# A change to a kernel

A Trainium2 kernel in raw Bass. Each change is traced through the code before it is run; then its result is given, and at the end why.

## The inputs

The reference program's inputs, by name, type and shape:

~~~text
x: float32 [32, 64, 256]
ctx_1024: float32 [32, 1601, 256]
mask_BxSxS2_bk0: bool [32, 64, 1601]
L0_xattn_Wq: float32 [256, 256]
L0_xattn_Wk: float32 [256, 256]
L0_xattn_Wv: float32 [256, 256]
L0_attn_in_proj_w: float32 [1024, 256]
L0_attn_conv_w: float32 [512, 4]
L0_attn_conv_b: float32 [512]
L0_attn_x_proj_w: float32 [33, 512]
L0_attn_A_log: float32 [512, 16]
L0_attn_D_param: float32 [512]
L0_attn_dt_w: float32 [512, 1]
L0_attn_dt_b: float32 [512]
L0_attn_out_w: float32 [256, 512]
L0_attn_ln_g: float32 [512]
L0_attn_ln_b: float32 [512]
L0_ffn_gate_weight: float32 [8, 256]
L0_ffn_shared_gate_up: float32 [1876, 256]
L0_ffn_shared_down: float32 [256, 938]
L0_ffn_experts_gate_up: float32 [8, 1876, 256]
L0_ffn_experts_down: float32 [8, 256, 938]
~~~

## The kernel

This version passes the check below. Parts that the changes do not touch are left out, as marked.

~~~python
from contextlib import ExitStack
import numpy as np
import concourse.bass as bass
from concourse import mybir
F32 = mybir.dt.float32
BF16 = mybir.dt.bfloat16
F16 = mybir.dt.float16
U8 = mybir.dt.uint8
U32 = mybir.dt.uint32
ALU = mybir.AluOpType
ACT = mybir.ActivationFunctionType
AX = mybir.AxisListType
P = 128
BATCH, SEQ, DIM = 32, 64, 256
TOKENS = BATCH * SEQ
TILES = TOKENS // P
HALVES = DIM // P
CTX = 1601
KROWS = CTX // P
KREST = CTX - KROWS * P
KT = KROWS + 1
INNER, STATE, TAPS = 512, 16, 4
Q = INNER // P
CHUNK = 512
CHUNKS = TOKENS // CHUNK
CB = CHUNK // SEQ
# ... lines 27 to 30 left out
SLOTS = 256
# ... lines 32 to 41 left out
def build(nc, x, ctx_rows, mask_t, wq, wk, wv_t, in_w_t, conv_w, conv_b, bc_w_t, dt_row_t, a_log,
# ... lines 43 to 55 left out
    with keep:
        xres = sb(keep, "xres", [P, TILES, DIM])
# ... lines 58 to 63 left out
        banks = [keep.enter_context(nc.psum_tensor(f"bank{i}", [P, 512], F32)) for i in range(8)]
# ... lines 65 to 67 left out
        def layernorm(tag, stack, before=None):
# ... lines 69 to 73 left out
            def vector(dve):
                for i in range(TILES):
                    if before:
                        before(dve, i)
                    dve.bn_stats(stats[:, i, :], xres[:, i, :]).then_inc(stats_done, 1)
# ... lines 79 to 82 left out
                dve.reciprocal(rstd[:, :], rstd[:, :]).then_inc(rstd_done, 1)
                dve.wait_ge(rstd_done, 1)
                for i in range(TILES):
                    dve.tensor_scalar(xn[:, i, :], xres[:, i, :], meanvar[:, i, 0:1], rstd[:, i:i + 1],
                                      ALU.subtract, ALU.mult).then_inc(xn_ready, 1)
# ... lines 88 to 107 left out
        with att:
            qk = [sb(att, f"qk_{n}", [P, HALVES, TOKENS], F16) for n in ("hi", "lo")]
            wv_sb = sb(att, "wv_sb", [P, HALVES, DIM])
            with ExitStack() as first:
# ... lines 112 to 123 left out
                with nc.Block() as block:
                    @block.sync
                    def _(sp):
                        for c in range(4):
                            sp.dma_start(xres[:, c * nx:(c + 1) * nx, :],
# ... lines 129 to 139 left out
                    def _(dve):
# ... lines 141 to 143 left out
                        for n in range(HALVES * CHUNKS):
                            h, c = n % HALVES, n // HALVES
                            dve.wait_ge(qk_hi, n + 1)
                            dve.tensor_tensor(qk[1][:, h, c * CHUNK:(c + 1) * CHUNK], banks[4 + n % 4][:, :],
                                              qk[0][:, h, c * CHUNK:(c + 1) * CHUNK], ALU.subtract).then_inc(qk_lo, 1)
                    @block.scalar
                    def _(act):
# ... lines 151 to 155 left out
                        for n in range(HALVES * CHUNKS):
                            h, c = n % HALVES, n // HALVES
                            act.wait_ge(qk_done, n + 1)
                            act.copy(qk[0][:, h, c * CHUNK:(c + 1) * CHUNK], banks[4 + n % 4][:, :]).then_inc(qk_hi, 1)
                    @block.tensor
                    def _(pe):
# ... lines 162 to 171 left out
                        for n in range(HALVES * CHUNKS):
# ... lines 173 to 175 left out
                            for k in range(HALVES):
                                mm = pe.matmul(banks[4 + n % 4][:, :], wqk[:, k, h * P:(h + 1) * P],
                                               xnT[:, k, c * CHUNK:(c + 1) * CHUNK],
                                               start=(k == 0), stop=(k == HALVES - 1))
                            mm.then_inc(qk_done, 1)
            with ExitStack() as st:
# ... lines 182 to 220 left out
                def wait(engine, semaphore, n):
                    if not (isinstance(n, int) and n <= 0):
                        engine.wait_ge(semaphore, n)
# ... lines 224 to 234 left out
                def copied(engine, base, c, g):
# ... lines 236 to 238 left out
                    wait(engine, s_, base * len(by) + c * len(by) + by.index(g) + 1 if exists(base, c) else 0)
                with nc.Block() as block:
                    @block.sync
                    def _(sp):
                        def load(base, c):
                            n, m = c % RAW, c % NAT
                            first = (base + c) * CTX
                            rows, rest = bass.ds(first, KROWS * P), bass.ds(first + KROWS * P, KREST)
                            wait(sp, nat_lo_a, base + c - 1)
                            wait(sp, nat_lo_b, base + c - 1)
                            sp.dma_start(raw[n][:, 0:KROWS, :],
                                         ctx_rows[rows, :].rearrange("(p t) d -> p t d", t=KROWS)).then_inc(ctx_in[n], 16)
                            sp.dma_start(mask_words[m][:, 0:KROWS, :],
                                         mask_t[rows, :].rearrange("(p t) q -> p t q", t=KROWS)).then_inc(ctx_in[n], 16)
# ... lines 253 to 261 left out
                    def _(dve):
# ... lines 263 to 278 left out
                        def sums(base, c, n):
# ... lines 280 to 282 left out
                            dve.tensor_reduce(rowsum[c % TWO][:, a:b], sc[c % TWO][:, a:b, :], AX.X, ALU.add).then_inc(s_sum, 1)
                            dve.wait_ge(s_sum, k)
                            dve.reciprocal(rowinv[c % TWO][:, a:b], rowsum[c % TWO][:, a:b]).then_inc(s_inv, 1)
                        def low(base, c, n):
                            a, b = PARTS[n]
                            dve.wait_ge(p_hi, 2 * base + 2 * c + n + 1)
                            dve.scalar_tensor_tensor(pr[c % TWO][1][:, a:b, :], sc[c % TWO][:, a:b, :], P_SCALE,
                                                     pr[c % TWO][0][:, a:b, :], ALU.mult, ALU.subtract).then_inc(p_lo, 1)
                        def turned_out(base, c, groups):
                            for g in groups:
                                a, b = GROUPS[g]
                                if g == 0:
                                    wait(dve, s_done, 2 * base + 2 * c - 2)
# ... lines 296 to 299 left out
                        def step(base, half, c):
# ... lines 301 to 306 left out
                            if c % 2 == 1 and exists(base, c - 3):
                                i = half + c // 2 - 1
                                dve.wait_ge(o_done, i + 1)
                                rows = xres[:, bass.ds(i, 1), :].rearrange("p o d -> p (o d)")
                                dve.tensor_tensor(rows, rows, OB[:, 0:DIM], ALU.add).then_inc(o_added, 1)
# ... lines 312 to 333 left out
                        dve.tensor_tensor(xres[:, i, :], xres[:, i, :], OB[:, 0:DIM], ALU.add).then_inc(o_added, 1)
                    @block.gpsimd
                    def _(pool):
# ... lines 337 to 342 left out
                        def normalize(base, c, n):
# ... lines 344 to 346 left out
                            pool.tensor_tensor(view, view, rowinv[c % TWO][:, a:b].unsqueeze(2).broadcast_to([P, b - a, SEQ]),
                                               ALU.mult).then_inc(p_full, 1)
# ... lines 349 to 362 left out
                    def _(act):
                        def copy_scores(base, c, n):
                            a, b = PARTS[n]
                            act.wait_ge(s_done, 2 * base + 2 * c + n + 1)
                            wait(act, p_lo, 2 * base + 2 * c - 2)
# ... lines 368 to 374 left out
                        def high(base, c, n):
                            a, b = PARTS[n]
                            act.wait_ge(p_full, 2 * base + 2 * c + n + 1)
                            wait(act, pv_done, base + c - 1)
                            act.mul(pr[c % TWO][0][:, a:b, :], sc[c % TWO][:, a:b, :], P_SCALE).then_inc(p_hi, 1)
                        def rows_hi(base, half, c, tiles, done):
                            a, b = tiles
                            act.wait_ge(ctx_in[c % RAW], 64 * half + 64 * (c // 2) + 64)
                            wait(act, pv_done, base + c - 3)
# ... lines 384 to 389 left out
                        def step(base, half, c):
# ... lines 391 to 408 left out
                            if exists(base, c - 1):
                                d = c - 1
                                pair = half + d // 2
                                act.wait_ge(pv_done, base + d + 1)
                                if d % 2 == 0:
                                    wait(act, o_done, pair - 1)
# ... lines 415 to 419 left out
                    def _(pe):
                        PASSES = ((0, 0), (0, 1), (1, 0))
                        def scores(base, c):
                            copied(pe, base, c, NG - 1)
                            copied(pe, base, c, BY_ACT[-1])
                            wait(pe, s_copied, 2 * base + 2 * c)
                            for n, (a, b) in enumerate(PARTS):
                                for t in range(a, b):
                                    i = 0
                                    for h in range(HALVES):
                                        for cp, qp in PASSES:
                                            mm = pe.matmul(SB[n][:, (t - a) * SEQ:(t - a + 1) * SEQ],
                                                           ctxT[c % TWO][:, t * HALVES + h, cp, :],
                                                           qk[qp][:, h, bass.ds((base + c) * SEQ, SEQ)],
# ... lines 434 to 447 left out
                        def weigh(base, c):
                            pe.wait_ge(p_lo, 2 * base + 2 * c + 2)
                            wait(pe, pv_copied, base + c)
# ... lines 451 to 458 left out
                        def project(i, n):
                            pe.wait_ge(pv_copied, 2 * i + 2)
                            wait(pe, o_added, i)
# ... lines 462 to 478 left out
        with ExitStack() as st:
# ... lines 480 to 482 left out
            bc_w = sb(st, "bc_w", [P, Q, 2 * STATE])
            dt_row = sb(st, "dt_row", [P, Q, P])
            a_neg = sb(st, "a_neg", [P, Q, STATE])
# ... lines 486 to 493 left out
            sel = sb(st, "sel", [6 * STATE, 2 * STATE, P // 2], U32)
# ... lines 495 to 497 left out
            loads = [(in_w, in_w_t.rearrange("(h p) e -> p h e", p=P)),
                     (cw, conv_w.rearrange("(q p) k -> p q k", p=P)), (cb, conv_b.rearrange("(q p) -> p q", p=P)),
                     (bc_w, bc_w_t.rearrange("(q p) n -> p q n", p=P)),
# ... lines 501 to 506 left out
            with nc.Block() as block:
# ... lines 508 to 514 left out
                def _(dve):
# ... lines 516 to 518 left out
                    for q in range(Q):
                        dve.tensor_scalar(d_diag[:, q, :], ident[:, :], dpar[:, q:q + 1], None, ALU.mult).then_inc(small_set, 1)
# ... lines 521 to 532 left out
            xb = sb(st, "xb", [P, Q, CHUNK])
            sz = sb(st, "sz", [P, Q, CHUNK])
            dt = sb(st, "dt", [P, 2, Q, CHUNK])
            xdt = sb(st, "xdt", [P, 2, Q, CHUNK])
            yc = sb(st, "yc", [P, Q, CHUNK])
            sq = sb(st, "sq", [P, Q, CHUNK])
            y_inv = sb(st, "y_inv", [P, CHUNK])
            bc_parts = sb(st, "bc_parts", [6 * STATE, 2, CHUNK], BF16)
            bc_mid = sb(st, "bc_mid", [2 * STATE, CHUNK], BF16)
            bc_rest = sb(st, "bc_rest", [2 * STATE, CHUNK])
            b_sb = [sb(st, f"b_sb{s}", [P, CHUNK]) for s in range(2)]
            dA = [sb(st, f"dA{s}", [P, Q, CB, SEQ]) for s in range(2)]
            u = [sb(st, f"u{s}", [P, Q, CHUNK]) for s in range(4)]
            sel16 = sel[:, :, :].bitcast(BF16)
            CC, BB, WORK, YY = banks[0:2], banks[2], banks[3], banks[4:8]
# ... lines 548 to 550 left out
            z_done, z_copied, z_silu = sem("z_done"), sem("z_copied"), sem("z_silu")
            conv_part, conv_done, xb_ready = sem("conv_part"), sem("conv_done"), sem("xb_ready")
            dt_done, bc_done = sem("dt_product_done"), sem("bc_product_done")
            dt_abs, dt_relu = sem("dt_abs"), sem("dt_relu")
            dt_z, dt_w, dt_r, dt_log = sem("dt_z"), sem("dt_one_plus_z"), sem("dt_rounding"), sem("dt_log")
            dt_log1p, dt_ready, xdt_ready = sem("dt_log1p"), sem("dt_ready"), sem("xdt_ready")
            part_step, parts_ready = sem("bc_part_step"), sem("bc_parts_ready")
# ... lines 558 to 561 left out
            mean_done, yc_ready, sq_ready, var_done = sem("mean_done"), sem("yc_ready"), sem("sq_ready"), sem("var_done")
            ystd, yrstd, ynorm, yaff, yfin = sem("y_std"), sem("y_rstd"), sem("y_norm"), sem("y_affine"), sem("y_final")
            op_done, op_added = sem("out_proj_done"), sem("out_proj_added")
            def wait(engine, semaphore, n):
                if not (isinstance(n, int) and n <= 0):
                    engine.wait_ge(semaphore, n)
            def steps(engine, step):
                step(-1, False, True, False)
                step(0, True, True, False)
                with engine.Fori(1, CHUNKS - 1) as c:
                    step(c, True, True, True)
                step(CHUNKS - 1, True, False, True)
                step(CHUNKS, False, False, True)
            def of(c, q):
                return (slice(None), bass.ds((c % 2) * Q + q, 1), slice(None))
            def flat(view):
                return view.rearrange("p o l -> p (o l)")
            def all_of(buffer, c):
                return buffer[:, bass.ds(c % 2, 1), :, :].rearrange("p s q l -> p (s q) l")
            dt_flat, xdt_flat = (v[:, :, :, :].rearrange("p s q l -> p (s q) l") for v in (dt, xdt))
            with nc.Block() as block:
                @block.tensor
                def _(pe):
                    def spread(c, n):
                        m = STATE * c + n
                        if n == 0:
                            pe.wait_ge(parts_ready, c + 1)
                        wait(pe, hc_ready, Q * m - Q)
                        wait(pe, b_copied, m)
                        parts = bc_parts[:, bass.ds(c % 2, 1), :].rearrange("k o l -> k (o l)")
                        pe.matmul(BB[:, :], sel16[:, n, :], parts, start=True, stop=True).then_inc(b_done, 1)
                        pe.matmul(CC[n % 2][:, :], sel16[:, n + STATE, :], parts, start=True, stop=True).then_inc(c_done, 1)
                    def gather(c, n):
                        m = STATE * c + n
                        for q in range(Q):
                            pe.wait_ge(hc_ready, Q * m + q + 1)
                            pe.matmul(YY[q][:, :], ident[:, :], u[n % 4][:, q, :], start=False, stop=(n == STATE - 1),
                                      skip_group_check=True).then_inc(hc_used, 1)
                    def skip(c):
                        pe.wait_ge(xb_ready, Q * c + Q)
                        for q in range(Q):
                            wait(pe, y_copied, Q * c - Q + q + 1)
                            pe.matmul(YY[q][:, :], d_diag[:, q, :], xb[:, q, :], start=True, stop=False,
                                      skip_group_check=True).then_inc(dx_done, 1)
                    def in_proj(c, k, done):
                        for h in range(HALVES):
                            mm = pe.matmul(WORK[:, :], in_w[:, h, k * P:(k + 1) * P],
                                           xnT[:, h, bass.ds(c * CHUNK, CHUNK)], start=(h == 0), stop=(h == HALVES - 1))
                        mm.then_inc(done, 1)
                    def channels(weight, rows, values):
                        for q in range(Q):
                            mm = pe.matmul(WORK[0:rows, :], weight(q), values[:, q, :], start=(q == 0), stop=(q == Q - 1))
                        return mm
                    def out_proj(c, pair):
                        for t in range(2 * pair, 2 * pair + 2):
                            for q in range(Q):
                                mm = pe.matmul(WORK[:, t % 2 * DIM:(t % 2 + 1) * DIM], yc[:, q, t * P:(t + 1) * P],
                                               out_w[:, q, :], start=(q == 0), stop=(q == Q - 1))
                        mm.then_inc(op_done, 1)
                    def step(c, core, pre, post):
                        for n in range(STATE):
                            if core:
                                if n == 0:
                                    skip(c)
                                gather(c, n)
                            if n < STATE - 2 and core:
                                spread(c, n + 2)
                            if n >= STATE - 2 and pre:
                                spread(c + 1, n + 2 - STATE)
                            if pre and n < Q:
                                if n > 0:
                                    pe.wait_ge(in_copied, Q * c + Q + n)
                                in_proj(c + 1, n, in_done)
                            if post and n == 4:
                                if pre:
                                    pe.wait_ge(in_copied, Q * c + 2 * Q)
                                pe.wait_ge(y_copied, Q * c)
                                channels(lambda q: mean_w[:, :], P, yc).then_inc(mean_done, 1)
                            if pre and n == 5:
                                if post:
# ... lines 642 to 655 stand in the diff
                                if n == 8:
                                    pe.wait_ge(ystd, c)
                                else:
                                    pe.wait_ge(z_copied, Q * c - Q + n - 8)
                                in_proj(c - 1, Q + n - 8, z_done)
                            if post and n == 13:
                                pe.wait_ge(z_copied, Q * c)
                                pe.wait_ge(yfin, Q * c)
                                out_proj(c - 1, 0)
                            if post and n == 14:
                                pe.wait_ge(op_added, 2 * c - 1)
                                out_proj(c - 1, 1)
                    pe.wait_ge(small_set, 1 + Q)
                    steps(pe, step)
                @block.scalar
                def _(act):
                    def states(c, n):
                        m = STATE * c + n
                        act.wait_ge(b_done, m + 1)
                        wait(act, xs_ready, Q * m - Q)
                        act.copy(b_sb[n % 2][:, :], BB[:, :]).then_inc(b_copied, 1)
                        if n == 0:
                            act.wait_ge(dt_ready, Q * c + Q)
                        wait(act, h_ready, Q * m - Q)
                        act.sem_inc(act_turn, 1)
                        for q in range(Q):
                            act.activation(dA[n % 2][:, q, :, 1:SEQ],
                                           flat(dt_flat[of(c, q)]).rearrange("p (b l) -> p b l", l=SEQ)[:, :, 1:SEQ],
                                           ACT.Exp, scale=a_neg[:, q, n:n + 1]).then_inc(dA_ready, 1)
                    def step(c, core, pre, post):
                        for n in range(STATE):
                            if post and n == 0:
                                for q in range(Q):
                                    act.wait_ge(hc_used, Q * (STATE * c - 1) + q + 1)
                                    act.copy(yc[:, q, :], YY[q][:, :]).then_inc(y_copied, 1)
                            if n == 0 and core:
                                states(c, 1)
                            elif n < STATE - 1 and core:
                                states(c, n + 1)
                            elif n == STATE - 1 and pre:
                                states(c + 1, 0)
                            if pre and 1 <= n <= Q:
                                q = n - 1
                                act.wait_ge(in_done, Q * c + Q + n)
                                wait(act, conv_done, Q * c + n)
                                act.copy(xpad[:, q, :, TAPS - 1:PADDED],
                                         WORK[:, :].rearrange("p (b l) -> p b l", l=SEQ)).then_inc(in_copied, 1)
                            if pre and n == 5:
# ... lines 704 to 710 stand in the diff
                                act.sem_inc(act_turn, 1)
                                for q in range(Q):
                                    act.activation(flat(xdt_flat[of(c + 1, q)]), WORK[:, :], ACT.Abs, bias=dtb[:, q:q + 1],
# ... lines 714 to 736 stand in the diff
                                for q in range(Q):
                                    act.wait_ge(ynorm, Q * c - Q + q + 1)
                                    act.activation(yc[:, q, :], yc[:, q, :], ACT.Identity, bias=lnb[:, q:q + 1],
                                                   scale=lng[:, q:q + 1]).then_inc(yaff, 1)
                            if post and n == 12:
                                act.wait_ge(z_copied, Q * c)
                                act.activation(sz[:, :, :], sz[:, :, :], ACT.Silu).then_inc(z_silu, 1)
                    act.wait_ge(padded, 3)
                    steps(act, step)
                @block.vector
                def _(dve):
                    dve.memset(xpad[:, :, :, 0:TAPS - 1], 0.0).then_inc(padded, 1)
                    for s in range(2):
                        dve.memset(dA[s][:, :, :, 0:1], 0.0).then_inc(padded, 1)
                    def scans(c, n):
                        m = STATE * c + n
                        for q in range(Q):
                            dve.wait_ge(dA_ready, Q * m + q + 1)
                            dve.wait_ge(xs_ready, Q * m + q + 1)
                            dve.tensor_tensor_scan(u[n % 4][:, q, :], dA[n % 2][:, q, :, :].rearrange("p b l -> p (b l)"),
                                                   u[n % 4][:, q, :], 0.0, ALU.mult, ALU.add).then_inc(h_ready, 1)
                    def times_c(c, n):
                        m = STATE * c + n
                        dve.wait_ge(c_done, m + 1)
                        for q in range(Q):
                            dve.wait_ge(h_ready, Q * m + q + 1)
                            dve.tensor_tensor(u[n % 4][:, q, :], u[n % 4][:, q, :], CC[n % 2][:, :], ALU.mult).then_inc(hc_ready, 1)
                    def convolve(c, q):
                        dve.wait_ge(in_copied, Q * c + q + 1)
                        row = xb[:, q, :].rearrange("p (b l) -> p b l", l=SEQ)
                        if q == 0:
                            wait(dve, dx_done, Q * c)
                            wait(dve, xdt_ready, Q * c)
                        dve.tensor_scalar(row, xpad[:, q, :, 0:SEQ], cw[:, q, 0:1], cb[:, q:q + 1],
                                          ALU.mult, ALU.add).then_inc(conv_part, 1)
                        for k in range(1, TAPS):
                            dve.wait_ge(conv_part, (Q * c + q) * (TAPS - 1) + k)
                            dve.scalar_tensor_tensor(row, xpad[:, q, :, k:k + SEQ], cw[:, q, k:k + 1], row,
                                                     ALU.mult, ALU.add).then_inc(conv_part if k < TAPS - 1 else conv_done, 1)
                    def split(c):
                        dve.wait_ge(bc_done, c + 1)
                        wait(dve, c_done, STATE * c - STATE)
                        bank = WORK[0:2 * STATE, :]
                        hi, mid, lo = (bc_parts[2 * STATE * k:2 * STATE * (k + 1), bass.ds(c % 2, 1), :].rearrange("k o l -> k (o l)")
                                       for k in range(3))
                        base = 5 * c
                        dve.tensor_copy(hi, bank).then_inc(part_step, 1)
                        dve.wait_ge(part_step, base + 1)
                        dve.tensor_tensor(bc_rest[:, :], bank, hi, ALU.subtract).then_inc(part_step, 1)
                        dve.wait_ge(part_step, base + 2)
                        dve.tensor_copy(bc_mid[:, :], bc_rest[:, :]).then_inc(part_step, 1)
                        dve.wait_ge(part_step, base + 3)
                        dve.tensor_copy(mid, bc_mid[:, :]).then_inc(part_step, 1)
# ... lines 790 to 795 stand in the diff
                                scans(c, n)
                            if post and n == 5:
# ... lines 798 to 816 stand in the diff
                                    dve.wait_ge(var_done, c)
                                wait(dve, dt_log1p, Q * c + Q)
# ... lines 819 to 841 stand in the diff
                    def states(c, n):
                        m = STATE * c + n
                        if n == 0:
                            pool.wait_ge(xdt_ready, Q * c + Q)
                        pool.wait_ge(b_copied, m + 1)
                        wait(pool, hc_used, Q * (m - 3))
                        pool.sem_inc(pool_turn, 1)
                        for q in range(Q):
                            pool.tensor_tensor(u[n % 4][:, q, :], flat(xdt_flat[of(c, q)]), b_sb[n % 2][:, :],
                                               ALU.mult).then_inc(xs_ready, 1)
                    def step(c, core, pre, post):
                        for n in range(STATE):
                            if n < STATE - 1 and core:
                                states(c, n + 1)
                            if n == STATE - 1 and pre:
                                states(c + 1, 0)
                            if pre and 10 <= n < 10 + Q:
                                q = n - 10
                                log1p, step_q = flat(xdt_flat[of(c + 1, q)]), flat(dt_flat[of(c + 1, q)])
                                pool.wait_ge(dt_log, c + 2)
                                pool.sem_inc(pool_turn, 1)
                                pool.tensor_tensor(log1p, sq[:, q, :], log1p, ALU.subtract).then_inc(dt_log1p, 1)
                                pool.wait_ge(dt_relu, Q * c + Q + q + 1)
                                pool.wait_ge(dt_log1p, Q * c + Q + q + 1)
                                pool.sem_inc(pool_turn, 1)
                                pool.tensor_tensor(step_q, step_q, log1p, ALU.add).then_inc(dt_ready, 1)
                    steps(pool, step)
        end_of_stage()
        with ExitStack() as st:
            X = EXPERTS
            gate_w = sb(st, "gate_w", [P, HALVES, X])
            consts = sb(st, "consts", [P, 2 * SLOT_TILES + X])
            tri = sb(st, "tri", [P, P])
            ones = sb(st, "ones", [P, P])
            pos_u = [sb(st, f"pos{k}", [P, TILES], U32) for k in range(TOPK)]
            share = [sb(st, f"share{k}", [P, TILES]) for k in range(TOPK)]
            eid_u = sb(st, "eid_u", [P, SLOT_TILES], U32)
            xh = [sb(st, f"xn_{n}", [P, HALVES, TOKENS], F16) for n in ("hi", "lo")]
            raw = [sb(st, f"raw_gu{h}", [P, 2 * FG * FP]) for h in range(HALVES)] + [sb(st, "raw_down", [FP, FG, DIM])]
            gu = [[sb(st, f"gu_{n}{w}", [P, HALVES, 2 * FG * FP], F16) for n in ("hi", "lo")] for w in range(2)]
            down = [[sb(st, f"down_{n}{w}", [FP, FG, DIM], F16) for n in ("hi", "lo")] for w in range(2)]
            consts_in, xsplit = sem("router_constants_in"), sem("xn_split")
            positions, eids_ready, one_set = sem("slots_known"), sem("slot_experts_known"), sem("ones_set")
            raw_in = [sem(f"raw_in{k}") for k in range(3)]
            w_hi = [sem(f"weights_hi{k}") for k in range(3)]
            w_lo = [sem(f"weights_lo{k}") for k in range(3)]
            scattered = sem("rows_scattered")
            small_st = ExitStack()
            vec, sca, ten, ln_copied = layernorm("c", small_st)
            xn = ten_rows[0]
            wide_ = [P, TILES, X]
            probs = sb(small_st, "probs", wide_)
            hot = [sb(small_st, f"hot{k}", wide_) for k in range(TOPK)]
            work = sb(small_st, "work", wide_)
            chosen = sb(small_st, "chosen", wide_)
            slot_of = sb(small_st, "slot_of", wide_)
            lmax = sb(small_st, "lmax", [P, TILES])
            top = sb(small_st, "top", [P, TILES, 8])
            topi = sb(small_st, "topi", [P, TILES, 8], U32)
            topf = sb(small_st, "topf", [P, TILES, 8])
            shifted = sb(small_st, "shifted", [P, X, TILES])
            carry = sb(small_st, "carry", [P, X, TILES])
            before = sb(small_st, "before", [P, X, TILES])
# ... lines 905 to 915 left out
            def load_raw(sp, k, row):
                if k < HALVES:
                    sp.dma_start(raw[k][:, :], gu_t[bass.ds(row * DIM + k * P, P), :]).then_inc(raw_in[k], 16)
                else:
                    sp.dma_start(raw[2][:, :, :], down_t[bass.ds(row * FG * FP, FG * FP), :]
                                 .rearrange("(g p) d -> p g d", p=FP)).then_inc(raw_in[2], 16)
            with nc.Block() as block:
# ... lines 923 to 933 left out
                def _(pool):
                    pool.wait_ge(positions, 1)
                    for t in range(TILES):
                        for k in range(TOPK):
                            pool.indirect_dma_start(out=xs_rows, out_offset=bass.IndirectOffsetOnAxis(ap=pos_u[k][:, t:t + 1], axis=0),
# ... lines 939 to 964 left out
                def _(dve):
# ... lines 966 to 981 left out
                    do(dve.tensor_reduce(lmax[:, :], probs[:, :, :], AX.X, ALU.add))
                    do(dve.reciprocal(lmax[:, :], lmax[:, :]))
                    do(dve.tensor_tensor(probs[:, :, :], probs[:, :, :], wide(lmax[:, :]), ALU.mult))
# ... lines 985 to 991 left out
                    do(dve.tensor_tensor(lmax[:, :], top[:, :, 0], top[:, :, 1], ALU.add))
                    do(dve.tensor_scalar(lmax[:, :], lmax[:, :], 1e-8, None, ALU.add))
                    do(dve.reciprocal(lmax[:, :], lmax[:, :]))
                    nums = consts[:, 0:X].unsqueeze(1).broadcast_to(wide_)
                    for k in range(TOPK):
                        do(dve.tensor_tensor(share[k][:, :], top[:, :, k], lmax[:, :], ALU.mult))
                        do(dve.tensor_tensor(hot[k][:, :, :], nums, wide(topf[:, :, k]), ALU.is_equal))
                    dve.tensor_tensor(chosen[:, :, :], hot[0][:, :, :], hot[1][:, :, :], ALU.add).then_inc(chosen_ready, 1)
# ... lines 1000 to 1008 left out
                    do(dve.tensor_tensor_scan(before[:, :, :].rearrange("p e t -> p (e t)"),
                                              carry[:, :, :].rearrange("p e t -> p (e t)"),
                                              shifted[:, :, :].rearrange("p e t -> p (e t)"), 0.0, ALU.mult, ALU.add))
                    do(dve.tensor_tensor(count[:, :], before[:, :, TILES - 1], totals[:, :, TILES - 1], ALU.add))
                    do(dve.tensor_tensor(cmp[:, 0:X, :], count[:, :].unsqueeze(2).broadcast_to([P, X, X]),
                                         consts[:, 2 * SLOT_TILES:].unsqueeze(1).broadcast_to([P, X, X]), ALU.is_gt))
                    do(dve.tensor_reduce(tiles_of[:, :], cmp[:, 0:X, :], AX.X, ALU.add))
                    do(dve.tensor_copy(tiles_sh[:, 1:X], tiles_of[:, 0:X - 1]))
                    do(dve.tensor_tensor_scan(first_tile[:, :], ones_x[:, :], tiles_sh[:, :], 0.0, ALU.mult, ALU.add))
                    do(dve.tensor_tensor(end_tile[:, :], first_tile[:, :], tiles_of[:, :], ALU.add))
                    do(dve.tensor_tensor(slot_of[:, :, :], ranks, before[:, :, :].rearrange("p e t -> p t e"), ALU.add))
                    do(dve.tensor_scalar(first_tile[:, :], first_tile[:, :], float(SLOTS), None, ALU.mult))
                    do(dve.tensor_tensor(slot_of[:, :, :], slot_of[:, :, :], first_tile[:, :].unsqueeze(1).broadcast_to(wide_), ALU.add))
                    for k in range(TOPK):
                        do(dve.tensor_tensor(work[:, :, :], slot_of[:, :, :], hot[k][:, :, :], ALU.mult))
                        do(dve.tensor_reduce(lmax[:, :], work[:, :, :], AX.X, ALU.add))
# ... lines 1025 to 1029 left out
                    do(dve.tensor_reduce(eid[:, :], cmp[:, :, :], AX.X, ALU.add))
                    do(dve.tensor_scalar(eid[:, :], eid[:, :], float(X - 1), 1.0, ALU.min, ALU.add))
                    dve.tensor_copy(eid_u[:, :], eid[:, :]).then_inc(eids_ready, 1)
                    dve.wait_ge(eids_ready, 1)
                    for k in range(HALVES):
                        dve.wait_ge(w_hi[k], 1)
                        dve.scalar_tensor_tensor(gu[0][1][:, k, :], raw[k][:, :], GU_SCALE, gu[0][0][:, k, :],
                                                 ALU.mult, ALU.subtract).then_inc(w_lo[k], 1)
# ... lines 1038 to 1091 left out
            with nc.Block() as block:
                @block.sync
                def _(sp):
                    def load_rows(j, p):
                        sp.dma_start(xs_in_sb[p][:, :, :], xs_rows[bass.ds(j * SLOTS, SLOTS), :]
                                     .rearrange("(t p) d -> p t d", p=P)).then_inc(xs_in[p], 16)
                    def window(m, half, p, u, w, kind, prev, nxt, opens, static):
                        def expert(unit):
                            return sp.value_load(eid_u[0:1, bass.ds(unit - 1, 1)], min_val=1, max_val=EXPERTS)
# ... lines 1101 to 1115 left out
                    for c in range(2):
# ... lines 1117 to 1121 left out
                        sp.dma_start(out[c * half * P:(c + 1) * half * P, :].rearrange("(i p) d -> p i d", p=P),
                                     xres[:, c * half:(c + 1) * half, :]).then_inc(stored, 16)
                    sp.wait_ge(stored, 32)
                @block.tensor
                def _(pe):
                    def wait(semaphore, n):
                        if not (isinstance(n, int) and n <= 0):
                            pe.wait_ge(semaphore, n)
                    def turn(c, p):
                        pe.wait_ge(xs_in[p], 16 * c + 16)
                        wait(xs_lo[p], c)
# ... lines 1133 to 1137 left out
                    def hidden(m, half, p, u, w, kind, opens):
# ... lines 1139 to 1141 left out
                        if kind == "slot":
                            pe.wait_ge(xs_lo[p], slot_tiles_to(half, p) + 1)
                            rows = [x[:, :, :] for x in xsT[p]]
                        else:
                            at = (m if m < E0 else m - SLOT_TILES) * SLOTS
                            rows = [x[:, :, at:at + SLOTS] for x in xh]
                        for g in range(PAIRS_F):
                            b = g % 2
                            wait(h32_ready[b], 2 * m + g // 2)
                            for bank, off in ((GB[b], 0), (UB[b], FG * FP)):
                                for f in range(2):
                                    col = off + (2 * g + f) * FP
                                    n = 0
                                    for h in range(HALVES):
                                        for wp, xp in PASSES:
                                            mm = pe.matmul(bank[0:FP, f * SLOTS:(f + 1) * SLOTS], gu[w][wp][:, h, col:col + FP],
                                                           rows[xp][:, h, :], start=(n == 0), stop=(n == 3 * HALVES - 1))
                                            n += 1
                            mm.then_inc(g_done[b], 1)
                    def project(m, p, u, w):
# ... lines 1162 to 1164 left out
                        for t in range(2):
                            wait(d_taken[t], m)
# ... lines 1167 to 1183 left out
                def _(act):
                    def wait(semaphore, n):
                        if not (isinstance(n, int) and n <= 0):
                            act.wait_ge(semaphore, n)
# ... lines 1188 to 1193 left out
                    def take(m, half, p):
                        for t in range(2):
                            act.wait_ge(d_done[t], m + 1)
                            if t == 0:
                                wait(ys_out[p], 16 * slot_tiles_to(half, p))
                            act.mul(ysb[p][:, t, :], DB[t][:, 0:DIM], 1.0 / (GU_SCALE * DOWN_SCALE)).then_inc(d_taken[t], 1)
                    def window(m, half, p, u, w, kind, prev, nxt, opens, static):
# ... lines 1201 to 1205 left out
                        for g in range(PAIRS_F):
# ... lines 1207 to 1209 left out
                            wait(h32_ready[b], n)
                            act.activation(sg[b][:, :, :], GB[b][0:FP, :].rearrange("p (f s) -> p f s", f=2), ACT.Silu,
                                           scale=1.0 / GU_SCALE).then_inc(sg_ready[b], 1)
                            if opens:
                                if g == 0:
                                    wait(d_done[1], 0 if static in (0, E0) else m - 1)
# ... lines 1216 to 1219 left out
                            if g == 0:
                                wait(d_done[1], m - 1)
# ... lines 1222 to 1226 left out
                def _(dve):
                    def wait(semaphore, n):
                        if not (isinstance(n, int) and n <= 0):
                            dve.wait_ge(semaphore, n)
                    def split_lo(k, u, w):
                        dve.wait_ge(w_hi[k], u + 1)
                        if k < HALVES:
                            dve.scalar_tensor_tensor(gu[w][1][:, k, :], raw[k][:, :], GU_SCALE, gu[w][0][:, k, :],
                                                     ALU.mult, ALU.subtract).then_inc(w_lo[k], 1)
                        else:
                            dve.scalar_tensor_tensor(down[w][1][:, :, :], raw[2][:, :, :], DOWN_SCALE, down[w][0][:, :, :],
                                                     ALU.mult, ALU.subtract).then_inc(w_lo[2], 1)
                    def add_shared(m):
                        tile = 2 * (m if m < E0 else m - SLOT_TILES)
                        for t in range(2):
                            dve.wait_ge(d_done[t], m + 1)
                            dve.scalar_tensor_tensor(xres[:, tile + t, :], DB[t][:, 0:DIM], 1.0 / (GU_SCALE * DOWN_SCALE),
                                                     xres[:, tile + t, :], ALU.mult, ALU.add).then_inc(d_taken[t], 1)
                    def window(m, half, p, u, w, kind, prev, nxt, opens, static):
# ... lines 1246 to 1250 left out
                        for g in range(PAIRS_F):
# ... lines 1252 to 1254 left out
                            dve.tensor_tensor(h32[b][:, :, :], sg[b][:, :, :], UB[b][0:FP, :].rearrange("p (f s) -> p f s", f=2),
                                              ALU.mult).then_inc(h32_ready[b], 1)
# ... lines 1257 to 1266 left out
                        for n in range(*COMBINE.get(static, (0, 0))):
                            t, k = n // TOPK, n % TOPK
                            wait(y_added, n)
                            wait(d_taken[t % 2], m if k == 0 else 0)
                            dve.wait_ge(y_in[n % 4], 16 * (n // 4 + 1))
                            dve.scalar_tensor_tensor(xres[:, t, :], yg[n % 4][:, :], share[k][:, t:t + 1], xres[:, t, :],
                                                     ALU.mult, ALU.add).then_inc(y_added, 1)
# ... lines 1274 to 1277 left out
                def _(pool):
                    def store(m, p):
                        for t in range(2):
                            pool.wait_ge(d_taken[t], m + 1)
                        pool.dma_start(ys_rows[bass.ds((m - SH) * SLOTS, SLOTS), :].rearrange("(t p) d -> p t d", p=P),
# ... lines 1283 to 1289 left out
                    for n in range(TILES * TOPK):
# ... lines 1291 to 1293 left out
                        pool.indirect_dma_start(out=yg[n % 4][:, :], out_offset=None, in_=ys_rows,
                                                in_offset=bass.IndirectOffsetOnAxis(ap=pos_u[k][:, t:t + 1], axis=0)
                                                ).then_inc(y_in[n % 4], 16)
def kernel(**inputs):
# ... lines 1298 to 1307 left out
    sel = np.zeros((3, 2 * STATE, 2 * STATE, P // 2), np.uint32)
    for n in range(2 * STATE):
        sel[:, n, n, :] = 0x3F803F80
    laid = {
# ... lines 1312 to 1322 left out
        "sel_in": sel.reshape(6 * STATE, 2 * STATE, P // 2),
# ... lines 1324 to 1335 left out
~~~

## The check

Each version is built for the chip and then run in the instruction-level simulator with its race detector on. The run must end, and the outputs must be finite and agree with the reference within bounds. A version can fail by a data race, a semaphore race, a deadlock, NaN or inf, wrong values, a read of memory that it has not written, or a refusal by the build. The simulator fills memory that was never written with NaN and refuses most reads of bytes that still belong to an earlier tile.

## Change 1, to the kernel above

~~~diff
--- before.py
+++ after.py
@@ -642,14 +642,14 @@
                                     pe.wait_ge(yc_ready, Q * c)
                                 pe.wait_ge(in_copied, Q * c + 2 * Q)
                                 pe.wait_ge(xb_ready, Q * c + 2 * Q)
+                                channels(lambda q: bc_w[:, q, :], 2 * STATE, xb).then_inc(bc_done, 1)
+                            if pre and n == 6:
+                                pe.wait_ge(part_step, 5 * c + 5 + 2)
                                 channels(lambda q: dt_row[:, q, :], P, xb).then_inc(dt_done, 1)
-                            if pre and n == 6:
-                                pe.wait_ge(dt_abs, Q * c + 2 * Q)
-                                pe.wait_ge(dt_relu, Q * c + 2 * Q)
-                                channels(lambda q: bc_w[:, q, :], 2 * STATE, xb).then_inc(bc_done, 1)
                             if post and n == 7:
                                 if pre:
-                                    pe.wait_ge(part_step, 5 * c + 5 + 2)
+                                    pe.wait_ge(dt_abs, Q * c + 2 * Q)
+                                    pe.wait_ge(dt_relu, Q * c + 2 * Q)
                                 pe.wait_ge(sq_ready, Q * c)
                                 channels(lambda q: mean_w[:, :], P, sq).then_inc(var_done, 1)
                             if post and 8 <= n < 8 + Q:
@@ -704,7 +704,12 @@
                                 for q in range(Q):
                                     act.wait_ge(conv_done, Q * c + Q + q + 1)
                                     act.activation(xb[:, q, :], xb[:, q, :], ACT.Silu).then_inc(xb_ready, 1)
-                            if pre and n == 6:
+                            if post and n == 6:
+                                wait(act, dt_log1p, Q * c + Q if pre else Q * CHUNKS)
+                                for q in range(Q):
+                                    act.wait_ge(yc_ready, Q * c - Q + q + 1)
+                                    act.activation(sq[:, q, :], yc[:, q, :], ACT.Square).then_inc(sq_ready, 1)
+                            if pre and n == 7:
                                 act.wait_ge(dt_done, c + 2)
                                 wait(act, xs_ready, Q * STATE * c)
                                 wait(act, dA_ready, Q * STATE * c)
@@ -714,23 +719,18 @@
                                                    scale=dtw[:, q:q + 1]).then_inc(dt_abs, 1)
                                     act.activation(flat(dt_flat[of(c + 1, q)]), WORK[:, :], ACT.Relu, bias=dtb[:, q:q + 1],
                                                    scale=dtw[:, q:q + 1]).then_inc(dt_relu, 1)
-                            if pre and n == 7:
+                            if pre and n == 8:
                                 act.wait_ge(dt_abs, Q * c + 2 * Q)
                                 act.sem_inc(act_turn, 1)
                                 z = all_of(xdt, c + 1)
                                 act.activation(z, z, ACT.Exp, scale=-1.0).then_inc(dt_z, 1)
-                            if post and n == 7:
-                                wait(act, dt_log1p, Q * c + Q if pre else Q * CHUNKS)
-                                for q in range(Q):
-                                    act.wait_ge(yc_ready, Q * c - Q + q + 1)
-                                    act.activation(sq[:, q, :], yc[:, q, :], ACT.Square).then_inc(sq_ready, 1)
                             if post and n == 8:
                                 act.wait_ge(var_done, c)
                                 act.activation(y_inv[:, :], WORK[:, :], ACT.Sqrt, bias=epsc[:, 0:1]).then_inc(ystd, 1)
                             if post and 9 <= n < 9 + Q:
                                 act.wait_ge(z_done, Q * c - Q + n - 8)
                                 act.copy(sz[:, n - 9, :], WORK[:, :]).then_inc(z_copied, 1)
-                            if pre and n == 9:
+                            if pre and n == 10:
                                 act.wait_ge(dt_r, c + 2)
                                 act.activation(sq[:, :, :], sq[:, :, :], ACT.Ln).then_inc(dt_log, 1)
                             if post and n == 10:
@@ -790,6 +790,10 @@
                         dve.tensor_tensor(bc_rest[:, :], bc_rest[:, :], bc_mid[:, :], ALU.subtract).then_inc(part_step, 1)
                         dve.wait_ge(part_step, base + 5)
                         dve.tensor_copy(lo, bc_rest[:, :]).then_inc(parts_ready, 1)
+                    def add(c, pair):
+                        dve.wait_ge(op_done, 2 * c + pair + 1)
+                        rows = xres[:, bass.ds(CHUNK // P * c + 2 * pair, 2), :].rearrange("p t d -> p (t d)")
+                        dve.tensor_tensor(rows, rows, WORK[:, :], ALU.add).then_inc(op_added, 1)
                     def step(c, core, pre, post):
                         for n in range(STATE):
                             if core:
@@ -798,19 +802,27 @@
                                 dve.wait_ge(mean_done, c)
                                 for q in range(Q):
                                     dve.tensor_tensor(yc[:, q, :], yc[:, q, :], WORK[:, :], ALU.subtract).then_inc(yc_ready, 1)
-                            if pre and n == 7:
+                            if pre and n == 6:
                                 split(c + 1)
-                            if post and n in (14, 15):
-                                pair = n - 14
-                                dve.wait_ge(op_done, 2 * c - 2 + pair + 1)
-                                tiles = CHUNK // P
-                                rows = xres[:, bass.ds(tiles * c - tiles + 2 * pair, 2), :].rearrange("p t d -> p (t d)")
-                                dve.tensor_tensor(rows, rows, WORK[:, :], ALU.add).then_inc(op_added, 1)
+                            if post and n == 13:
+                                dve.wait_ge(z_silu, c)
+                                for q in range(Q):
+                                    dve.wait_ge(yaff, Q * c - Q + q + 1)
+                                    dve.tensor_tensor(yc[:, q, :], yc[:, q, :], sz[:, q, :], ALU.mult).then_inc(yfin, 1)
+                            if post and n == 14:
+                                add(c - 1, 0)
                             if core:
                                 times_c(c, n)
                             if pre and 1 <= n <= Q:
                                 convolve(c + 1, n - 1)
-                            if pre and n == 8:
+                            if post and n == 9:
+                                dve.wait_ge(ystd, c)
+                                dve.reciprocal(y_inv[:, :], y_inv[:, :]).then_inc(yrstd, 1)
+                                dve.wait_ge(yrstd, c)
+                                dve.wait_ge(sq_ready, Q * c)
+                                for q in range(Q):
+                                    dve.tensor_tensor(yc[:, q, :], yc[:, q, :], y_inv[:, :], ALU.mult).then_inc(ynorm, 1)
+                            if pre and n == 9:
                                 z = all_of(xdt, c + 1)
                                 dve.wait_ge(dt_z, c + 2)
                                 if post:
@@ -819,23 +831,13 @@
                                 dve.tensor_scalar(sq[:, :, :], z, 1.0, None, ALU.add).then_inc(dt_w, 1)
                                 dve.wait_ge(dt_w, c + 2)
                                 dve.scalar_tensor_tensor(z, sq[:, :, :], -1.0, z, ALU.add, ALU.subtract).then_inc(dt_r, 1)
-                            if post and n == 9:
-                                dve.wait_ge(ystd, c)
-                                dve.reciprocal(y_inv[:, :], y_inv[:, :]).then_inc(yrstd, 1)
-                                dve.wait_ge(yrstd, c)
-                                dve.wait_ge(sq_ready, Q * c)
-                                for q in range(Q):
-                                    dve.tensor_tensor(yc[:, q, :], yc[:, q, :], y_inv[:, :], ALU.mult).then_inc(ynorm, 1)
-                            if post and n == 12:
-                                dve.wait_ge(z_silu, c)
-                                for q in range(Q):
-                                    dve.wait_ge(yaff, Q * c - Q + q + 1)
-                                    dve.tensor_tensor(yc[:, q, :], yc[:, q, :], sz[:, q, :], ALU.mult).then_inc(yfin, 1)
                             if pre and n == 14:
                                 for q in range(Q):
                                     dve.wait_ge(dt_ready, Q * c + Q + q + 1)
                                     dve.tensor_tensor(flat(xdt_flat[of(c + 1, q)]), xb[:, q, :], flat(dt_flat[of(c + 1, q)]),
                                                       ALU.mult).then_inc(xdt_ready, 1)
+                            if post and n == 15:
+                                add(c - 1, 1)
                     steps(dve, step)
                 @block.gpsimd
                 def _(pool):
~~~

### Trace

1. Hunks in order.
 - Tensor queue: `bc_w` product moves from n=6 to n=5, `dt_row` product from n=5 to n=6. Before n=6 there is now `part_step, 5 * c + 5 + 2`; before the variance product at n=7, `dt_abs`/`dt_relu`. All use bank 3 (`WORK`).
 - Scalar queue: Square into `sq` from n=7 to n=6; Abs/Relu from 6 to 7; Exp from 7 to 8; Ln from 9 to 10.
 - Vector queue: new helper `add(c, pair)` (`op_done`, `op_added`, `xres`, `WORK`).
 - Vector step: `split` to n=6; the `yfin` multiply to n=13, ahead of `times_c`; `add(c - 1, 0)` at n=14 ahead of `times_c`; the `ynorm` block stays at n=9, now ahead of the log1p arithmetic, which moves from 8 to 9; `add(c - 1, 1)` at n=15, now last in the iteration, behind `times_c`.

2. Does the prologue `step(-1, False, True, False)` still run? n=5 waits `xb_ready` ≥ 4, then `bc_done`=1. Vector n=6 enters `split(0)`, whose wait is `bc_done` ≥ 1. Tensor n=6 waits `part_step` ≥ 5·(-1)+7 = 2, the count once the subtract from `bank` has finished. Then `dt_done`=1 meets scalar n=7's `c + 2` = 1. Exp gives `dt_z`=1, vector n=9 gives `dt_r`=1, and Ln gives `dt_log`=1 for gpsimd's n=10. No cycle here.

3. Could dt's product overwrite the bc product in bank 3 too soon? `split` reads `bank` only in its first `tensor_copy` and the first subtract, increments base+1 and base+2. With c+1 as argument, base+2 = 5c+7, exactly the awaited number. The variance product then waits for 4c+8 Abs and Relu completions. Both evacuations are covered.

4. Is `sq` safe under its three uses? Square at n=6 waits `dt_log1p` ≥ 4c+4, the previous gpsimd readers. The vector write at n=9 waits `var_done, c` under `if post`, after the variance product has read `sq`. Ln waits `dt_r, c + 2`. `yc` is rescaled only after `dve.wait_ge(sq_ready, Q * c)`. These accesses remain ordered.

5. Middle trip c=1, queue heads from n=6 on. Scalar n=6 needs `yc_ready` ≥ 4 from vector n=5, printed ahead of `split`. Scalar n=7 first does `states(1, 8)`, whose spread stands in tensor n=6, then waits for `dt_done` ≥ 3, also tensor n=6. Tensor n=7 needs that scalar work. Scalar n=8 needs `var_done` ≥ 1; vector n=9 needs `ystd` ≥ 1 and `dt_z` ≥ 3, both from scalar n=8. Scalar n=10 needs `ynorm` and `dt_r`, both from vector n=9. Nothing points backwards.

6. The tail of that trip. Vector n=13 waits `z_silu` ≥ 1, produced at scalar n=12 after z bank copies fed by tensor n=8..11. Tensor n=13 needs `times_c(1, 13)`, which follows the `yfin` block, and then `yfin` ≥ 4. `add(0, 0)` waits `op_done` ≥ 1 from tensor n=13; tensor n=14 waits `op_added` ≥ 1. `add(0, 1)` waits `op_done` ≥ 2. The counts equal the removed expression `2 * c - 2 + pair + 1`, so no deadlock arises.

7. The removed position of the second add carried an ordering. Previously it stood ahead of `times_c(c, 15)`, so `hc_ready` from state 15 followed it on the vector queue, a strict FIFO according to the Trainium skill. Tensor's `gather(c, 15)` waits for that `hc_ready`, and therefore stood behind the add. Now `times_c(c, 15)` signals first. What else keeps the next writer of bank 3 away?

8. For a next step with a core: before `in_proj(c + 1, 0, ...)` or the mean product, tensor runs `gather(c, 0)` of that step, waiting for `hc_ready` from that step's `times_c(c, 0)`. That vector work is queued behind the previous step's `add`, and completes after it. So the moved add is protected for loop trips and for `step(3, True, False, True)`.

9. The last step is `step(4, False, False, True)`: TOKENS = 2048, CHUNK = 512, CHUNKS = 4. With `core` and `pre` false, tensor has no skip, gather, spread or in_proj before n=4. Its first act is:
 `if post and n == 4:` → `pe.wait_ge(y_copied, Q * c)` (16) → `channels(lambda q: mean_w[:, :], P, yc)`, writing all of `WORK`.

10. Trace `y_copied`=16 backwards. Scalar in step 4, n=0 waits `hc_used` up to 4·63+4 = 256, then copies `YY[q]` to `yc`. `hc_used`=256 comes from `gather(3, 15)`, whose final wait is `hc_ready` ≥ 256. That is the last increment of `times_c(3, 15)`. The vector queue continues after it with `add(2, 1)`: wait `op_done` ≥ 6, then `dve.tensor_tensor(rows, rows, WORK[:, :], ALU.add).then_inc(op_added, 1)`. Its read of bank 3 is not in the chain to the mean product.

11. Does another wait close it? The last `op_added` wait by tensor before this point is at step 3, n=14: `2 * c - 1` = 5, which is `add(2, 0)`; `add(2, 1)` brings 6. Tensor's n=15 in step 3 has only `gather(3, 15)`. Scalar's step 3 tail and step 4 n=0 contain no wait on `op_added`. `steps` calls step 3 and then step 4 directly, with no barrier between. The product's `if pre:` wait is skipped, and would be on `in_copied` anyway.

12. Consequence: the mean matmul of step 4 writes bank 3, all four quadrants, while `add(2, 1)` may still be reading the same columns. Usual timing may let the add finish first, since it directly follows `times_c` and the other path passes a gather and a scalar copy; that is timing, not order. The Trainium skill states that a TensorE write and a VectorE read in one bank × quadrant must be kept apart by a semaphore. No happens-before edge remains.

13. Remaining operands are unchanged in dtype and memory; `add` has one PSUM input, legal for VectorE. Its row index 4(c-1)+2·pair matches the removed `tiles * c - tiles + 2 * pair`. Nothing points to a build refusal or wrong arithmetic.

14. Weighing: data flow, counts and progress hold throughout, and the loop body is ordered. The one fault is the epilogue: the move of `add(c - 1, 1)` behind `times_c` loses the edge from the step 3 add to the step 4 mean product. The forecast is that the race detector reports bank 3 between the tensor write and the vector read.

Verdict before the run: it fails with a data race (chance of passing: 8 in 100).

### Result

The version failed with a data race.

~~~text
PsumBankConflict: PSUM bank conflict (core 0): PE WRITE(bank3) and the earlier DVE READ(bank3) both use PSUM bank 3, partitions 0-31, and nothing orders them: the earlier instruction is DVE instruction #1321 and engine PE is only synchronized with DVE instructions through #1320.
Prior Instruction I-8279 : DVE TensorTensor wait:S[out_proj_done]>=6 out=[dt.float32@xres_set+2560:[[4096, 128], [1, 512]]] in=[dt.float32@xres_set+2560:[[4096, 128], [1, 512]], dt.float32@bank3_set:[[512, 128], [1, 512]]] op=AluOpType.add  update:S[out_proj_added]++1
Current Instruction I-5716 :  PE Matmult wait:S[y_copied]>=16 out=[dt.float32@bank3_set:[[512, 128], [1, 512]]] in=[dt.float32@yc_set:[[2048, 128], [1, 512]], dt.float32@mean_w_set:[[128, 128], [1, 128]]] start_tensor_calc=True stop_tensor_calc=False tile_size=(128, 128) tile_position=(0, 0) 
~~~

## Trying a fix

Steps 9 to 12 of the trace found this. DVE instruction #1321, waiting `out_proj_done` >= 6, is `add(2, 1)`; the PE Matmult waiting `y_copied` >= 16 is step 4's mean product. PE is synchronized only through #1320, so it needs a wait for `op_added` >= 6.

~~~diff
--- before.py
+++ after.py
@@ -636,4 +636,6 @@
                                 if pre:
                                     pe.wait_ge(in_copied, Q * c + 2 * Q)
+                                if not pre:
+                                    pe.wait_ge(op_added, 2 * c - 2)
                                 pe.wait_ge(y_copied, Q * c)
                                 channels(lambda q: mean_w[:, :], P, yc).then_inc(mean_done, 1)
~~~

In step 4 the wait asks for 6, which `add(2, 1)` supplies; its own input comes from `out_proj(2, 1)` at n=14 of step 3, earlier on the tensor queue, so no cycle forms. Step 3 also takes the branch and asks for 4, already supplied by step 2's adds. Other bank 3 writes remain ordered through `hc_ready` or existing waits. The remaining risk is a second fault later in the run, hidden by this one. Chance of passing: 91 in 100.

The patched version passed the check.

The run confirms the cure: nothing is reported with the added wait, though the patched version was not run on a chip. In step 4 it gives up only the overlap of `add(2, 1)` with the mean product, which was the fault. In step 3 it asks for 4, an order `gather(3, 0)` already gave, so `if not core:` would be narrower. A scalar wait for the same count before the last `YY` copy of step 4 would also do, but it would order that copy behind the add as well, which nothing requires.

## Why change 1 failed

The deciding rule is the Trainium skill's: a TensorE write and a VectorE read of one bank and quadrant must be semaphore-ordered. Before the change the second add stood ahead of `times_c(c, 15)`, so the chain `hc_ready`, `gather(3, 15)`, `hc_used`, scalar copy, `y_copied` carried its completion to the mean product.

On a chip an overlap raises `PSUM_COLLISION` and gives wrong reads. Whether they overlap in time there is not run.

The trace in hindsight. Steps 7 to 12 decided it, and they hold: the lost order at `times_c(c, 15)`, the protection by `gather(c, 0)` in steps with a core, and the bare last step. Their numbers recount correctly: 4·63+4 = 256, the last earlier `op_added` wait at 2·3-1 = 5, and the moved add as the sixth increment.

Step 12's remark that usual timing may let the add finish first is not run; the message shows only that nothing orders it.

To carry over. When an instruction moves behind a signalling one on its queue, check every later access on another engine that conflicts with it, over the same bytes or the same PSUM bank and quadrant, and that was ordered only through that signal. Check the prologue and epilogue trips separately, where the branches that restore the order are switched off.
